# A change to a kernel

A Trainium2 kernel in Tile. Each change is traced through the code before it is run; then its result is given, and at the end why.

## The inputs

From the reference program:

~~~python
kernel_name = 'mk_adj_preln_d2_adj_512_122af1'
def setup_inputs(seed: int = 0):
    np.random.seed(seed)
    _w = jnp.asarray
    def _rec_inputs():
        import jax
        import jax.numpy as jnp
        _gk = jax.random.key(seed)
        x = -0.0002928 + 1 * jax.random.normal(jax.random.fold_in(_gk, 1), (3327, 512), jnp.float32)
        _a = jax.random.bernoulli(jax.random.fold_in(_gk, 2), 0.00480914, (3327, 3327))
        _a = jnp.logical_or(_a, jnp.swapaxes(_a, -1, -2))
        _a = jnp.logical_or(_a, jnp.eye(3327, dtype=bool))
        _af = _a.astype(jnp.float32)
        _af = _af * jax.random.uniform(jax.random.fold_in(_gk, 3), (3327, 3327), jnp.float32, 0.05, 5.41998)
        adj = _af
        return x, adj
    x, adj = _rec_inputs()
    def _L0_gnn_setup():
        import jax, jax.numpy as jnp
        import numpy as np
        N = 8192
        D = 512
        key = jax.random.key(seed)
        ks = jax.random.split(key, 6)
        s = 1.0 / np.sqrt(D)
        return {'x': jax.random.normal(ks[0], (N, D), jnp.float32), 'spatial_encoding': jax.random.normal(ks[1], (N, N), jnp.float32), 'edge_encoding': jax.random.normal(ks[2], (N, N), jnp.float32), 'Wq': jax.random.normal(ks[3], (D, D), jnp.float32) * s, 'bq': jnp.zeros((D,), jnp.float32), 'Wk': jax.random.normal(ks[4], (D, D), jnp.float32) * s, 'bk': jnp.zeros((D,), jnp.float32), 'Wv': jax.random.normal(ks[5], (D, D), jnp.float32) * s, 'bv': jnp.zeros((D,), jnp.float32)}
    _L0_gnn_all = _L0_gnn_setup()
    _L0_gnn_in = {k: v for k, v in _L0_gnn_all.items() if k in ('Wq', 'bq', 'Wk', 'bk', 'Wv', 'bv', )}
    del _L0_gnn_all
    def _L1_gnn_setup():
        import jax, jax.numpy as jnp
        import numpy as np
        N = 4096
        D_IN = 512
        D_OUT = 512
        key = jax.random.key(seed)
        k1, k2, k3 = jax.random.split(key, 3)
        X = jax.random.normal(k1, (N, D_IN), dtype=jnp.float32)
        A = jax.random.uniform(k2, (N, N), dtype=jnp.float32)
        W = jax.random.normal(k3, (D_OUT, D_IN), dtype=jnp.float32) * (1.0 / np.sqrt(D_IN))
        return {'X': X, 'A': A, 'W': W}
    _L1_gnn_all = _L1_gnn_setup()
    _L1_gnn_in = {k: v for k, v in _L1_gnn_all.items() if k in ('W', )}
    del _L1_gnn_all
    return {
        "x": x,
        "adj": adj,
        "L0_gnn_Wq": _L0_gnn_in["Wq"],
        "L0_gnn_bq": _L0_gnn_in["bq"],
        "L0_gnn_Wk": _L0_gnn_in["Wk"],
        "L0_gnn_bk": _L0_gnn_in["bk"],
        "L0_gnn_Wv": _L0_gnn_in["Wv"],
        "L0_gnn_bv": _L0_gnn_in["bv"],
        "L1_gnn_W": _L1_gnn_in["W"],
    }
~~~

## The kernel

This version passes the check below. Parts that the changes do not touch are left out, as marked.

~~~python
import itertools
import math
from contextlib import ExitStack, contextmanager
import concourse.bass as bass
import concourse.tile as tile
from concourse import mybir
from concourse.masks import make_identity
from concourse._compat import with_exitstack
F32 = mybir.dt.float32
AF = mybir.ActivationFunctionType
ALU = mybir.AluOpType
AX = mybir.AxisListType
P = 128
# ... lines 14 to 17 left out
ORDER = ("p5", "p1", "p6", "p7", "p2", "p3", "p4")
B_OF = {"p1": "B11", "p2": "B21", "p3": "B22", "p4": "T4", "p5": "T1", "p6": "T2", "p7": "T3"}
A_OF = {"p1": "A11", "p2": "A12", "p3": "S4", "p4": "A22", "p5": "S1", "p6": "S2", "p7": "S3"}
SUMS = ("S3", "S1", "S2", "S4")
HALF = 13
PAIRS = 6
# ... lines 24 to 44 left out
):
    nc = tc.nc
    NP, D = x.shape
    DC = D // P
    NT = NP // P
    scale = 1.0 / math.sqrt(D)
    E = D // 2
    arena = ctx.enter_context(tc.tile_pool(name="arena", bufs=1))
    banks = ctx.enter_context(tc.tile_pool(name="banks", bufs=1, space=bass.MemoryType.PSUM))
    def large(k, shape, name):
        return arena.tile(shape, F32, name=name, tag=f"large{k}")
    def mid(k, shape, name):
        return arena.tile(shape, F32, name=name, tag=f"mid{k}")
    def half(k, shape, name):
        return arena.tile(shape, F32, name=name, tag=f"half{k}")
    def bank(k, name):
        return banks.tile([P, BW], F32, name=name, tag=f"bank{k}")
    def ring(*slots):
        turn = itertools.cycle(slots)
# ... lines 64 to 68 left out
    def in_order(*engines):
        traced = nc.cur_bb.bb.instructions
        before = traced[-1]
        yield
        begin = next(k for k in reversed(range(len(traced))) if traced[k] is before) + 1
        last = {}
        for ins in traced[begin:]:
            if ins.engine in engines:
                if ins.engine in last:
                    tc.add_manual_dep(ins, last[ins.engine].name,
                                      mybir.DependencyInfo(mybir.DependencyClass.NoSync, mybir.DependencyReason.DATA),
                                      reason="in_order")
                last[ins.engine] = ins
    const = ctx.enter_context(tc.tile_pool(name="const", bufs=1))
    dram = ctx.enter_context(tc.tile_pool(name="dram", bufs=1, space=bass.MemoryType.DRAM))
# ... lines 84 to 105 left out
    rowd = [[dram.tile([P, D], F32, name=f"row{g}_{i}") for i in range(NT)] for g in range(3)]
    normd = {k: [dram.tile([1, 2 * 4 * P], F32, name=f"norm{m}_{k}") for m in range(2)] for k in range(4)}
    t2d = [[dram.tile([P, 4, P], F32, name=f"t2{g}_{t}") for t in range(PAIRS + 1)] for g in range(3)]
    def four_sums(o, g):
        yield nc.vector.tensor_add(o[:, 0:2], g[:, 0:4:3], g[:, 1:2].to_broadcast([P, 2, g.shape[-1]]))
        yield nc.vector.tensor_add(o[:, 2], o[:, 1], g[:, 0])
        yield nc.vector.tensor_add(o[:, 3], o[:, 2], g[:, 2])
    def four_differences(b, first=0):
        if first == 0:
            yield nc.vector.tensor_sub(b[4], b[0], b[1])
        yield nc.vector.tensor_add(b[5], b[3], b[4])
        yield nc.vector.tensor_sub(b[6], b[1], b[3])
        yield nc.vector.tensor_sub(b[7], b[2], b[5])
# ... lines 119 to 121 left out
    def norm(src, kept=None):
        st = small.tile([P, 6], F32, name="st")
        nc.vector.bn_stats(st, src)
        mv = small.tile([P, 2], F32, name="mv") if kept is None else kept
        nc.vector.bn_aggr(mv, st)
        ve = small.tile([P, 1], F32, name="ve")
        nc.vector.tensor_scalar(ve, mv[:, 1:2], EPS, None, op0=ALU.add)
        rstd = small.tile([P, 1], F32, name="rstd") if kept is None else kept[:, 1:2]
        nc.gpsimd.tensor_tensor(rstd, ve, mhalf, op=ALU.pow)
        def bias():
# ... lines 132 to 134 left out
        return rstd, bias
    PACKS = ((0, 4), (4, 3), (7, 3), (10, 3))
    TURN = (1, 2, 0, 3)
    A = {"m1": 0, "p2": 1, "p4": 2, "p5": 3, "p6": 4, "p7": 5, "p3": 6}
    B = {"m1": 0, "p2": 2, "p3": 3, "p5": 4, "p6": 5, "p7": 6, "p4": 7}
    hp = [large(k, [P, 7, 2, n * P], f"hp{k}") for k, (_, n) in enumerate(PACKS)]
    def h_of(t, product, c):
        k = next(k for k, (a, n) in enumerate(PACKS) if a <= t < a + n)
        o = (t - PACKS[k][0]) * P
        return hp[k][:, A[product], c, o : o + P]
    def psum_ring(*ks):
        turn = itertools.cycle(ks)
        return lambda name: bank(next(turn), name)
    x_bank, y_bank, z_bank, tp_bank = psum_ring(0, 1), psum_ring(2, 3), psum_ring(4, 5), psum_ring(6, 7)
    class Chain:
        before = None
        def __init__(self, product, first, more, last):
# ... lines 152 to 154 left out
            product(Z, "p5", True)
            first(3, Z, -1)
            product(X, "p2", True)
            more(0, X)
            product(Y, "p6", False)
            first(1, Y, -1)
            Chain.finish()
            product(Z, "p3", False)
            more(1, Z)
            product(Y, "p7", False)
            more(3, Y)
            def rest():
                product(Y, "p4", False)
                first(2, Y, 1)
                last()
            Chain.before = rest
# ... lines 171 to 186 left out
    for c in range(DC):
# ... lines 188 to 191 left out
        if c > 0:
            for (_, i), queue in zip(order[2 * c - 2 : 2 * c], (nc.sync, nc.scalar)):
# ... lines 194 to 198 left out
    idle = bank(5, "idle")
    for _ in range(8):
        nc.tensor.matmul(idle[:, :P], zero, zero, start=True, stop=True)
    def h_transposed(k, tp_bank=tp_bank):
        a, n = PACKS[k]
        for _, i in (o for o in order if o[0] == k):
            xt = first.pop(i) if i in first else load_x(i)
            rstd, bias = norm(xt)
            ht = n_ring([P, D], "ht")
            nc.scalar.activation(ht, xt, AF.Relu, bias=bias(), scale=rstd)
            nc.sync.dma_start(rowd[0][ROW[i]], ht)
# ... lines 210 to 219 left out
            yield
# ... lines 221 to 226 left out
    class Turned:
        def __init__(self, k):
# ... lines 229 to 231 left out
            for _, i in (o for o in order if o[0] == k):
                xt = load_x(i)
                rstd, bias = norm(xt, stats[:, :, i // HALF * n + i % HALF - a])
                ht = n_ring([P, D], "ht")
                nc.scalar.activation(ht, xt, AF.Relu, bias=bias(), scale=rstd)
                self.row = nc.sync.dma_start(rowd[0][ROW[i]], ht)
            self.stats = stats
        def turn(self):
            k, stats, n = self.k, self.stats, PACKS[self.k][1]
            pt, by_row = tp_bank("tp"), half(3, [P, P], "by_row")
            for m in range(2):
                nc.tensor.transpose(pt[: 2 * n, m * P : (m + 1) * P], stats[:, m], ident)
                rows = by_row[32 * m : 32 * m + 2 * n]
                nc.scalar.copy(rows, pt[: 2 * n, m * P : (m + 1) * P])
                nc.sync.dma_start(normd[k][m][0, : 2 * self.w].rearrange("(i p) -> i p", p=P), rows)
        def load(self):
# ... lines 248 to 250 left out
            for y, blocks in enumerate(((a11, a12), (self.other, a22))):
                c0 = ROW[y * HALF + PACKS[k][0]] * P
                xs = xT[:, c0 : c0 + w].rearrange("(z c p) e -> z p c e", z=2, p=P)
                for z, to in enumerate(blocks):
                    after(nc.sync.dma_start(to, xs[z]), self.row)
            self.norms = []
            for m in range(2):
                self.norms.append(half(m, [P, 2, BW], "norms")[:, :, :w])
                self.loaded = nc.sync.dma_start(
                    self.norms[m], normd[k][m][0:1, : 2 * w].rearrange("a (y e) -> a y e", y=2).to_broadcast([P, 2, w]))
        def parts(self):
            o, (a11, a12, a22, s1, s2, s3, s4) = self.other, (hp[self.k][:, j] for j in range(7))
            mean, by = ([e[:, y : y + 1].to_broadcast([P, 2, self.w]) for y in range(2)] for e in self.norms)
            nc.gpsimd.tensor_sub(a11, a11, mean[0])
            nc.gpsimd.tensor_sub(a12, a12, mean[0])
            def scaled(v, y):
                return nc.vector.scalar_tensor_tensor(v, v, 0.0, by[y], op0=ALU.max, op1=ALU.mult)
            yield nc.vector.tensor_sub(a22, a22, mean[1])
            yield scaled(a22, 1)
            yield nc.vector.tensor_sub(o, o, mean[1])
            yield scaled(o, 1)
            yield nc.vector.tensor_add(s1, a22, o)
            yield scaled(a11, 0)
            yield nc.vector.tensor_add(s2, s1, a11)
            yield scaled(a12, 0)
            yield nc.vector.tensor_add(s4, a12, s2)
            yield nc.vector.tensor_add(s3, a11, o)
    def project_q(k, beside=iter(()), late=0):
# ... lines 279 to 281 left out
        places = itertools.count()
        def place():
            if next(places) >= late:
                next(beside, None)
        def chain(o):
            def product(ps, name, start):
                for c in range(2):
                    nc.tensor.matmul(ps[:, :w], M[B[name]][:, c, o * P : (o + 1) * P], hp[k][:, A[name], c],
                                     start=start and c == 0, stop=c == 1, skip_group_check=True)
            def first(j, ps, sign):
                d = 2 * (j % 2) + o
                nc.scalar.activation(qs[j][:, o, :w], ps[:, :w], AF.Identity, bias=u[:, d : d + 1], scale=float(sign))
                place()
            def more(j, ps):
                nc.vector.tensor_add(qs[j][:, o, :w], qs[j][:, o, :w], ps[:, :w])
                place()
            def last():
# ... lines 299 to 305 left out
            Chain(product, first, more, last)
        for o in range(2):
            chain(o)
    ps = [bank(k, "mm") for k in range(DC)]
    begun = h_transposed(TURN[0], psum_ring(6, 7, 4, 5))
    weighed = half(12, [P, D], "weighed")
    for c in range(DC):
        if c == DC - 1:
            for _ in itertools.islice(begun, 4):
# ... lines 315 to 317 left out
        else:
            nc.vector.scalar_tensor_tensor(weighed, w_k[c // 2][:, c % 2], bq_sb[:, c : c + 1], weighed,
                                           op0=ALU.mult, op1=ALU.add)
# ... lines 321 to 323 left out
    for r in range(DC):
        for z in range(2):
            turned = -scale if r < 2 and z == 0 else scale
            nc.scalar.mul(M[2 * (r // 2) + z][:, r % 2], ps[r][:, z * E : (z + 1) * E], turned)
    nc.vector.scalar_tensor_tensor(M[4], M[0], -1.0, M[1], op0=ALU.mult, op1=ALU.subtract)
# ... lines 329 to 332 left out
    pu = bank(0, "pu")
    for r in range(DC):
        nc.tensor.matmul(pu[:, r : r + 1], weighed[:, r * P : (r + 1) * P], ones, start=True, stop=True)
    nc.vector.tensor_scalar(u, pu[:, :DC], scale, None, op0=ALU.mult)
# ... lines 337 to 344 left out
    with in_order(nc.vector.engine):
        parts = fourth.parts()
        project_q(TURN[2], parts, 4)
        for _ in parts:
# ... lines 349 to 365 left out
    def more_queries(n, qt):
        wd = Q[groups[n][0]]
        qt += [half(k, [P, 2, Q[0]], "qt")[:, :, :wd] for k in q_slots[n % 2][4:]]
        for _ in four_differences(qt):
            yield
        nc.scalar.mul(qt[0], qt[0], -1.0)
        yield
    def adjacency(s, q, t):
        wd, c = Q[s], q * Q[s]
        g = [take([P, 2, Q[0]], f"g{k}")[:, :, :wd] for k, take in enumerate(g_rings)]
# ... lines 376 to 380 left out
    class Pair:
# ... lines 382 to 386 left out
        def to(self, dst):
            return dst[self.s][self.t][:, :, self.c : self.c + self.wd]
        def sum_of_adjacency(self, m):
# ... lines 390 to 393 left out
            parts = ((0, 0), (0, 1)) if m == 0 else ((1, 1), (0, 1))
            nc.vector.tensor_add(o, *(g[k][:, y] for k, y in parts))
            for k, y in parts:
# ... lines 397 to 399 left out
            if m == 1:
                nc.sync.dma_start(self.to(sumd)[:, 0:2], self.o)
        def multiply(self, qt):
            wd, g = self.wd, self.g
            a = [g[0][:, 0], g[0][:, 1], g[1][:, 0], g[1][:, 1]]
            def product(ps, name, start):
                for k in range(2):
                    nc.tensor.matmul(ps[:, :wd], h_of(self.t, name, k), qt[B[name]][:, k], start=start and k == 0,
                                     stop=k == 1, skip_group_check=True)
            def first(n, ps, sign):
                nc.vector.scalar_tensor_tensor(a[n], a[n], 2.0, ps[:, :wd], op0=ALU.mult,
                                               op1=ALU.add if sign > 0 else ALU.subtract)
                if n == 2:
                    nc.scalar.activation(g[1], g[1], AF.Exp, **({"bias": pad} if self.t == HALF - 1 else {}))
                    nc.sync.dma_start(self.to(pd)[:, 0:2], g[1])
# ... lines 415 to 424 left out
        def s1(self):
            s1 = self.g[0][:, 1]
            nc.vector.tensor_add(s1, s1, self.g[1][:, 1])
            nc.sync.dma_start(self.to(pd)[:, 2:4], self.g[0])
        def s2(self):
            nc.vector.tensor_add(self.e[:, 1], self.g[0][:, 0], self.g[0][:, 1])
            nc.sync.dma_start(self.to(pd)[:, 4:6], self.e)
        def s4(self):
            self.last = fours[:, self.t % 2, : self.wd]
            nc.vector.tensor_add(self.last, self.e[:, 1], self.g[1][:, 0])
            nc.sync.dma_start(self.to(pd)[:, 6], self.last)
        def gather(self, m):
            if self.t == 0 and m == 0:
                Pair.acc = acc_ring([P, 2, Q[0]], "acc")[:, :, : self.wd]
            acc, new = Pair.acc, self.last if m else self.g[0][:, 1]
# ... lines 440 to 443 left out
        def total(self, m):
# ... lines 445 to 450 left out
            nc.vector.tensor_reduce(by_32[:, c0 : c0 + self.wd // 32],
                                    Pair.turned[:, m].rearrange("p (j e) -> p j e", e=32), axis=AX.X, op=ALU.add)
    pairs = {}
    fours = mid(12, [P, 2, Q[0]], "s4")
    steps = [(n, t) for n in range(len(groups)) for t in range(HALF)]
    def fetch(k):
        if k < len(steps):
            pairs[k] = Pair(*steps[k])
    def beside_of(k):
        def on(j, what, *args):
            if 0 <= j < len(steps):
                getattr(pairs[j], what)(*args)
        def difference():
            if k < len(steps) and steps[k][1] >= 6:
# ... lines 465 to 482 left out
    with in_order(*(e.engine for e in (nc.vector, nc.tensor, nc.gpsimd, nc.sync))):
        for k, (n, t) in enumerate(steps):
# ... lines 485 to 492 left out
        k = len(steps)
# ... lines 494 to 505 left out
    def place_totals():
        tiled = job_ring([P, P], "tiled")
        for k in range(P // 32):
            nc.vector.tensor_reduce(tiled[:, 32 * k : 32 * k + 32], ident.rearrange("p (a e) -> p e a", e=32), axis=AX.X, op=ALU.add)
        ps = bank(ROLE["p8"], "tot")[:, : 4 * NT]
        nc.tensor.matmul(ps, tiled, by_32, start=True, stop=True)
        ps = ps.rearrange("p (i a) -> p i a", a=4)
        for a in range(4):
            nc.scalar.copy(tot[32 * a : 32 * a + 32, :], ps[32 * a : 32 * a + 32, :, a])
    steps_of_scores = steps
    ROLE = {"p1": 0, "p6": 2, "p7": 4, "p5": 6, "p2": 7, "p3": 1, "p4": 5, "p8": 3}
    def seven():
        return {r: bank(ROLE[r], r) for r in ("p6", "p7", "p5", "p2", "p3", "p4", "p1")}
    verdict = []
    def judge():
        if N < NP:
            other = small.tile([P, 1], F32, name="other")
            nc.vector.tensor_sub(other, tot[:, NT - 2 : NT - 1], tot[:, NT - 1 :])
            nc.vector.scalar_tensor_tensor(tot[:, NT - 1 :], other, padding, tot[:, NT - 1 :], op0=ALU.mult, op1=ALU.add)
# ... lines 525 to 531 left out
        ps = bank(ROLE["p8"], "p8")
# ... lines 533 to 535 left out
        verdict.append(ps)
    def judged():
        ps, one = verdict[0], small.tile([1, 4], F32, name="one")
# ... lines 539 to 555 left out
    def prepare():
        wv_w1.append(weights(wvT))
        bvs.append(half(11, [P, D], "bv_sb"))
# ... lines 559 to 562 left out
    def prepared():
        nc.vector.reciprocal(rs, tot)
        nc.vector.tensor_scalar(dg, dg, 1.0, None, op0=ALU.add)
        nc.gpsimd.tensor_tensor(sd, dg, mh, op=ALU.pow)
        nc.scalar.mul(nsd, sd, -1.0)
    wv_w1 = []
    W, differences = [], []
    def other_weights():
        b11, b21, b22, t1, t2, t3 = blocks((11, 12, 13), "w1")
        b12, t4 = (mid(k, [P, 2, E], "w1") for k in (10, 11))
        W.extend((b11, b12, b21, b22, t1, t2, t3, t4))
# ... lines 574 to 577 left out
        differences.append(four_differences(W))
    def difference():
        next(differences[0])
    def turn_sign():
        nc.scalar.mul(W[0], W[0], -1.0)
    nsd = const.tile([P, NT], F32, name="nsd")
    parts = {}
    def view(k, j):
        if k not in parts:
            n = PACKS[k][1]
            parts[k] = large(k, [P, n, 4, Q[0]], f"part{k}")
        return parts[k][:, j]
    def turns(*views):
        turn = itertools.cycle(views)
# ... lines 592 to 597 left out
    now = [0]
    posted = []
    def post(dst, src):
        posted.append((now[0], lambda: nc.scalar.dma_start(dst, src)))
    def deliver(before):
        while posted and posted[0][0] < before:
            posted.pop(0)[1]()
    def set_up():
# ... lines 606 to 608 left out
            cts[s] = [[free.pop()[:, : H[s]] for d in range(DC)] for y in range(2)]
        cts["to"] = [free.pop() for k in range(2)]
    spare = [(mid, k) for k in range(10, 15)]
    job_ring = ring(*spare[2:], (half, 14))
    x_slots = [lambda k=k: view(2, 1).rearrange("p a w -> p (a w)")[:, k * D : (k + 1) * D] for k in range(3)]
    x_slots = itertools.cycle([*x_slots, lambda: mid(10, [P, D], "xt")])
    h_ring = ring((mid, 11))
    ts_slots = [lambda k=k: view(2, 1).rearrange("p a w -> p (a w)")[:, k * D : (k + 1) * D] for k in range(3)]
    ts_slots = itertools.cycle([*ts_slots, *(lambda k=k: mid(k, [P, D], "ts") for k in range(12, 15))])
    xr_slots = [lambda k=k: view(2, 1).rearrange("p a w -> p (a w)")[:, k * D : (k + 1) * D] for k in range(3)]
    xr_slots = itertools.cycle([*xr_slots, *(lambda f=f, k=k: f(k, [P, D], "xr") for f, k in (*spare[:3], (half, 14)))])
    out_ring = ring(*((half, k) for k in (11, 12, 13)), *spare[3:])
    xr_last = ring(*((half, k) for k in (4, 5, 6)))
    out_last = ring((half, 12), (half, 13), *spare[2:], (half, 14))
    def left(g, s, what, t):
        js = [HALF - 1] if t is None else [t, t + PAIRS]
        a = a_ring().rearrange("p a w -> p (a w)")[:, : len(js) * H[s]].rearrange("p (k w) -> p k w", k=len(js))
        diagonals = []
        for k, j in enumerate(js):
            if g == 0:
                nc.sync.dma_start(a[:, k], pd[s][j][:, E_AT[what], :])
                continue
            if what in SUMS:
                nc.sync.dma_start(a[:, k], sumd[s][j][:, SUMS.index(what), :])
                continue
            y, z = int(what[1]) - 1, int(what[2]) - 1
            r0, c0 = ROW[z * HALF + j] * P, STRIPS[s] * P + y * H[s]
            nc.sync.dma_start(a[:, k], adjT[r0 : r0 + P, c0 : c0 + H[s]])
            d = diagonal(a[:, k], r0, c0)
            if d:
                diagonals.append((a[:, k, d[0]], d[1]))
        return a.rearrange("p k (y w) -> p k y w", y=2), diagonals
    class Right:
        def __init__(self, g, r, t):
            self.g, self.r = g, r
            self.its = (HALF - 1,) if t is None else (t, t + PAIRS)
            self.n = len(self.its)
            self.t2 = t2d[g][PAIRS if t is None else t]
        def rows(self, dst, h, z):
            for k, i in enumerate(self.its):
                src = rowd[self.g][ROW[h * HALF + i]]
                nc.sync.dma_start(dst[:, k], src if z is None else src[:, z * E : (z + 1) * E])
        def load(self):
            n, r = self.n, self.r
            self.b = b_ring([P, 8, P], "b")
            self.own = self.b[:, 0 : 2 * n].rearrange("p (k z) e -> p k (z e)", k=n)
            if r in ("p5", "p6"):
                self.two = r_ring([P, 2, D], "rows")[:, :n]
                self.rows(self.two, 0, None)
            if r in ("p7", "p4"):
                self.one = r_ring([P, 2, E], "rows")[:, :n]
                if r == "p7":
                    self.rows(self.one, 1, 1)
                else:
                    nc.sync.dma_start(self.one, self.t2[:, 0 : 2 * n].rearrange("p (k z) e -> p k (z e)", k=n))
            if r != "p5":
                self.rows(self.own, *{"p1": (0, 0), "p6": (1, 1), "p7": (0, 1), "p2": (1, 0), "p3": (1, 1), "p4": (1, 0)}[r])
        def make(self):
            own, r = self.own, self.r
            if r == "p5":
                yield nc.vector.tensor_sub(own, self.two[:, :, 0:E], self.two[:, :, E:D])
            if r == "p6":
                yield nc.vector.tensor_add(own, own, self.two[:, :, 0:E])
                yield nc.vector.tensor_sub(own, own, self.two[:, :, E:D])
                post(self.t2[:, 0 : 2 * self.n], self.b[:, 0 : 2 * self.n])
            if r in ("p7", "p4"):
                yield nc.vector.tensor_sub(own, own, self.one)
            if self.n == 2:
                yield from four_differences([self.b[:, k] for k in range(8)])
# ... lines 678 to 683 stand in the diff
            for a, d in self.diagonals:
                yield nc.vector.tensor_add(a, a, d)
            if self.t is None:
                return
            self.o = o_ring3()[:, :, : Q[self.s]]
            yield from four_sums(self.o, self.a.rearrange("p k y w -> p (k y) w"))
        def multiply(self, ps):
            a, b, w = self.a, self.right.b, Q[self.s]
# ... lines 692 to 706 stand in the diff
            def region(y, z):
# ... lines 708 to 718 stand in the diff
            nc.scalar.copy(c11, p["p1"])
            nc.vector.tensor_sub(c22, p["p6"], c11)
            nc.vector.tensor_add(c21, c22, p["p7"])
            nc.vector.tensor_sub(c12, c22, p["p5"])
            nc.vector.tensor_sub(c22, c21, p["p5"])
            if self.last:
                for o, c, op in zip(self.parts(self.regions[2]), (c11, c12, c21, c22), (ALU.add, ALU.subtract, ALU.add, ALU.add)):
                    nc.vector.tensor_tensor(o, o, c, op=op)
        def rest(self, ps, names=("p2", "p3", "p4", "p8")):
            p = {k: ps[k][:, : self.width] for k in ("p2", "p3", "p4", "p8")}
            if self.last:
                for o, k in zip(self.parts(self.regions[2]), p):
                    if k in names:
# ... lines 732 to 753 stand in the diff
    class Job:
        def __init__(self, k, s, j):
            self.k, self.s, self.j = k, s, j
        def load(self):
            s, j, w = self.s, self.j, H[self.s]
            self.a, self.b = (job_ring([P, H[0]], "job")[:, :w] for _ in range(2))
            r0, c0 = ROW[self.k * HALF + j] * P, STRIPS[s] * P
            nc.sync.dma_start(self.a, sumd[s][j][:, 1 + self.k])
            nc.sync.dma_start(self.b, adjT[r0 : r0 + P, c0 : c0 + w])
            self.d = diagonal(self.b, r0, c0)
        def make(self):
            nc.vector.tensor_add(self.a, self.a, self.b)
            if self.d:
                nc.vector.tensor_add(self.a[:, self.d[0]], self.a[:, self.d[0]], self.d[1])
            post(sumd[self.s][self.j][:, 2 + self.k], self.a)
    def times_weights(i, w):
        s, y, k = where(i)
        ps = bank(ROLE["p8"], "p8")
        for d in range(DC):
            nc.tensor.matmul(ps, cts[s][y][d][:, k * P : (k + 1) * P], w[d], start=d == 0, stop=d == DC - 1)
        return ps
    xts = {}
    def attend_load(i):
        xts[i] = next(x_slots)()
        nc.scalar.dma_start(xts[i], x[i * P : (i + 1) * P])
    def attend(i):
        xt, ps = xts[i], times_weights(i, wv_w1[0])
        nc.vector.scalar_tensor_tensor(xt, ps, rs[:, i : i + 1], xt, op0=ALU.mult, op1=ALU.add)
        nc.vector.tensor_add(xt, xt, bvs[0])
# ... lines 783 to 791 stand in the diff
    AFTER = ((0, 0), (0, 2), (0, 4), (0, 6), (1, 1), (1, 3), (1, 5))
    class Temp:
        def __init__(self, *its):
            self.its = its
        def blocks(self):
            return [[cts[s][y][2 * z + c][:, k * P : (k + 1) * P] for c in range(2)]
                    for s, y, k in map(where, self.its) for z in range(2)]
        def sums(self):
            a11, a12, a21, a22 = self.blocks()
            self.o = half(14, [P, 4, 2, P], "rows")
            for k, x, y in ((1, a21, a22), (2, None, a11), (3, None, a12), (0, a11, a21)):
                for c in range(2):
                    yield nc.vector.tensor_add(self.o[:, k, c], self.o[:, {2: 1, 3: 2}[k], c] if x is None else x[c], y[c])
        def product(self, j):
            name, h, new, n, sign = PARTS[j]
            if j == 0:
                self.ps = bank(ROLE["p8"], "pw").rearrange("p (k e) -> p k e", k=2)
                self.to = [next(ts_slots)() for _ in self.its]
            left, ps = {"m1": 0, "p2": 1, "p4": 3}.get(name), self.ps[:, h]
            for c in range(2):
                a = self.o[:, {"p7": 0, "p5": 1, "p6": 2, "p3": 3}[name], c] if left is None else self.blocks()[left][c]
                nc.tensor.matmul(ps, a, W[B[name]][:, c], start=new and c == 0, stop=c == 1, skip_group_check=True)
            i = self.its[n // 2]
            to, by = self.to[n // 2][:, n % 2 * E : (n % 2 + 1) * E], (sd if sign > 0 else nsd)[:, i : i + 1]
            if name in ("p2", "p5", "p6", "p4"):
                nc.scalar.mul(to, ps, by)
            else:
                nc.vector.scalar_tensor_tensor(to, ps, by, to, op0=ALU.mult, op1=ALU.add)
            if j == len(PARTS) - 1:
                for i, ts in zip(self.its, self.to):
                    post(rowd[2][i], ts)
    xrs = {}
    def finish_load(i, z=(0, 1)):
        c0, c1 = z[0] * E, (z[-1] + 1) * E
        xrs[i] = next(xr_slots)()
        nc.scalar.dma_start(xrs[i][:, c0:c1], x1d[i][:, c0:c1])
    def last_load(i):
        xr = xr_last([P, 2, E], "xr")
        for k in range(2):
            xrs[i + k] = xr[:, k]
            nc.scalar.dma_start(xr[:, k], x1d[i + k][:, 0:E])
    def turned(i, z, spot):
        s, y, k = where(i)
        pt = bank(spot, "pt")
        for d in range(z[0] * DC // 2, (z[-1] + 1) * DC // 2):
            nc.tensor.transpose(pt[:, d * P : (d + 1) * P], cts[s][y][d][:, k * P : (k + 1) * P], ident)
        return pt
    turned_last = {}
    def turn_last(i):
        turned_last[i] = turned(i, (0,), LAST[i - 20])
    LAST = tuple(ROLE[p] for p in ("p6", "p7", "p5", "p2", "p3", "p1"))
    def finish(i, z=(0, 1), spot=None, queue=nc.scalar):
        c0, c1 = z[0] * E, (z[-1] + 1) * E
        xr = xrs[i]
        pt = turned(i, z, ROLE["p8"]) if spot is None else turned_last[i]
        o = (out_ring if spot is None else out_last)([P, D], "r")
        nc.scalar.activation(o[:, c0:c1], pt[:, c0:c1], AF.Relu, scale=sd[:, i : i + 1])
        nc.vector.tensor_add(o[:, c0:c1], o[:, c0:c1], xr[:, c0:c1])
        posted.append((now[0], lambda: queue.dma_start(out[i * P : (i + 1) * P, c0:c1], o[:, c0:c1])))
    every = (*range(PAIRS), None)
    rights = {(g, r, t): Right(g, r, t) for g in range(3) for r in ORDER for t in every}
    steps = [Step(g, r, s, t, rights[g, r, t]) for g in range(3) for r in ORDER for s in range(2) for t in every]
    between = {}
    def number_of(g, r, s, t):
        return ((g * len(ORDER) + r) * 2 + s) * len(every) + t
    def at(k, what, *args):
        between.setdefault(k, []).append((what, args))
    early = []
    for g in range(3):
        for n, r in enumerate(ORDER):
            for t, e in enumerate(every):
                k = number_of(g, n, 0, t)
                rh = rights[g, r, e]
                for what, when in ((rh.load, k - 5), (rh.make, k - 3)):
                    if when < 0:
                        early.append(what)
# ... lines 868 to 871 left out
    for n, job in enumerate(jobs):
# ... lines 873 to 875 left out
    def rows(g, k, i, *z):
        if g == 0:
            at(k - 2, attend_load, i)
            at(k, attend, i)
            at(k + 1, attended, i)
        else:
            at(k - 2, finish_load, i, *z)
            at(k, finish, i, *z)
    k = number_of(0, 5, 1, 2)
    for i in ROW:
        if steps[k].t is None:
            k += 1
        rows(0, k, i)
        k += 1
    inserted, sums_of = {}, {}
    k = number_of(1, 5, 1, 2)
    for n in range(0, NT, 2):
        if steps[k].t is None:
            k += 1
        w = Temp(*ROW[n : n + 2])
        sums_of[k] = w.sums
        for j, (later, m) in enumerate(AFTER):
            inserted.setdefault((k + later, m), []).append((w, j))
        k += 2
    within = {}
    for (n, s, t), its in {
        (5, 1, 1): (0,), (5, 1, 2): (1,), (5, 1, 3): (2,), (5, 1, 4): (3,), (5, 1, 5): (4,),
        (6, 0, 1): (5,), (6, 0, 2): (6, 14), (6, 0, 3): (15, 16), (6, 0, 4): (17, 18),
        (6, 1, 1): (19, 7), (6, 1, 2): (8, 9), (6, 1, 3): (10, 11), (6, 1, 4): (12, 13),
    }.items():
        for i, when in zip(its, (between, within)):
            if i is not None:
                k = number_of(2, n, s, t)
                at(k - 2, finish_load, i)
                when.setdefault(k, []).append((finish, (i,)))
    for t, i in enumerate(range(20, NT)):
        rows(2, number_of(2, 4, 0, t + 2), i, (1,))
    for n, i in enumerate(range(20, NT, 2)):
        at(number_of(2, 6, 1, 2) + n, last_load, i)
    for k, what in ((1, totals), (3, place_totals), (2, prepare), (6, prepared), (8, judge), (9, judged)):
        at(k, what)
    k = number_of(1, 4, 0, 0)
    at(k, other_weights)
    for n in range(4):
        at(k + 3 + n, difference)
    at(k + 8, turn_sign)
    for k in range(3):
        steps[k].load()
    for what in early:
        for _ in what() or ():
            pass
    for k in range(2):
        for _ in steps[k].sums():
            pass
    banks_of, gathers = {}, {}
    resting = []
    waiting = []
    def flow(tasks):
        for what, args in tasks:
            yield from what(*args) or (None,)
    def first_of(parts):
        while parts:
            for _ in parts[0]:
                yield
            parts.pop(0)
    def do(part, n=None):
        for _ in itertools.islice(part, n):
            pass
    def run(k):
        step, now[0] = steps[k], k
        if k + 3 < len(steps):
            steps[k + 3].load()
        if step.t == 0:
# ... lines 949 to 962 stand in the diff
            do(sums_of.pop(k)())
        for j, _ in enumerate(itertools.chain((None,), step.multiply(banks_of))):
            for w, n in inserted.get((k, j), ()):
                w.product(n)
            if j == 4 and t == PAIRS - 1 and gatherer.last:
                gatherer.first(banks_of)
            for what, args in within.get(k, ()) if j == 4 else ():
                what(*args)
            if j == 2 and k in sums_of:
                sums = sums_of.pop(k)()
                do(sums, 4)
                waiting.insert(1, sums)
            elif weighs and j > 0:
# ... lines 976 to 981 stand in the diff
                for n, names in enumerate((("p2", "p3"), ("p4", "p8"))):
                    gatherer.rest(banks_of, names)
# ... lines 984 to 998 stand in the diff
        elif resting:
            waiting.append(resting.pop(0))
            added += 1
        waiting.append(flow([(what, args) for what, args in between.get(k, ()) if "load" not in what.__name__]))
        if (k + 1, 0) not in inserted and (k + 1, 1) not in inserted:
            do(first_of(waiting))
        while len(waiting) > added:
            do(waiting.pop(0))
    with in_order(*(e.engine for e in (nc.vector, nc.tensor, nc.gpsimd, nc.scalar, nc.sync))):
        for k in range(len(steps)):
            run(k)
        deliver(len(steps))
        now[0] = len(steps)
        for n, i in enumerate(range(20, NT)):
            finish(i, (0,), LAST[n], nc.scalar if n % 2 else nc.sync)
        deliver(len(steps) + 1)
    return flags[0]
@with_exitstack
def general_kernel(
    ctx: ExitStack,
    tc: tile.TileContext,
    x: bass.AP,
    adj: bass.AP,
    adjT: bass.AP,
    wq: bass.AP,
    wk: bass.AP,
    wvT: bass.AP,
    bq: bass.AP,
    bv: bass.AP,
    w1T: bass.AP,
    out: bass.AP,
):
    nc = tc.nc
    N, D = x.shape
    DC = D // P
    NT = (N + P - 1) // P
    NB = (N + BW - 1) // BW
    TB = BW // P
    scale = 1.0 / math.sqrt(D)
    def rows(i):
        return min(P, N - i * P)
    def width(b):
        return min(BW, N - b * BW)
    def tiles_of(b):
        return range(b * TB, min(NT, (b + 1) * TB))
    def pieces(n):
        m = n - n % 16
        return [(0, m), (m, n)] if m and m < n else [(0, n)]
    def load(dst, src, n):
        for a, z in pieces(n):
            nc.sync.dma_start(dst[a:z], src[a:z])
    def store(dst, src, n):
        for a, z in pieces(n):
            nc.sync.dma_start(dst[a:z], src[a:z])
    const = ctx.enter_context(tc.tile_pool(name="const", bufs=1))
    held = ctx.enter_context(tc.tile_pool(name="held", bufs=1))
    work = ctx.enter_context(tc.tile_pool(name="work", bufs=2))
    psum = ctx.enter_context(tc.tile_pool(name="psum", bufs=2, space=bass.MemoryType.PSUM))
    dram = ctx.enter_context(tc.tile_pool(name="dram", bufs=1, space=bass.MemoryType.DRAM))
    ident = const.tile([P, P], F32, name="ident")
    make_identity(nc, ident)
    mhalf = const.tile([P, 1], F32, name="mhalf")
    nc.vector.memset(mhalf, -0.5)
    bq_sb = const.tile([P, DC], F32, name="bq_sb")
    nc.sync.dma_start(bq_sb, bq)
    qh = [held.tile([P, DC, TB * P if b < NB - 1 else len(tiles_of(b)) * P], F32, name=f"qh{b}")
          for b in range(NB)]
    def h1(i):
        b, t = divmod(i, TB)
        return qh[b][: rows(i), :, t * P : (t + 1) * P]
    x1d = [dram.tile([rows(i), D], F32, name=f"x1d{i}") for i in range(NT)]
    def layernorm(dst, src, n):
# ... lines 1071 to 1075 left out
        nc.vector.tensor_scalar(ve[:n], mv[:n, 1:2], EPS, None, op0=ALU.add)
        rstd = work.tile([P, 1], F32, name="rstd")
        nc.gpsimd.tensor_tensor(rstd[:n], ve[:n], mhalf[:n], op=ALU.pow)
        nc.vector.tensor_scalar(dst, src, mv[:n, 0:1], rstd[:n], op0=ALU.subtract, op1=ALU.mult)
    with tc.tile_pool(name="kv", bufs=1) as kv:
        hT = [kv.tile([P, DC, width(b)], F32, name=f"hT{b}") for b in range(NB)]
        v = [kv.tile([P, D], F32, name=f"v{i}") for i in range(NT)]
        with tc.tile_pool(name="proj", bufs=1) as proj:
            def load_x(i):
                xt = proj.tile([P, D], F32, name="xt", bufs=4)
                load(xt, x[i * P : i * P + rows(i)], rows(i))
# ... lines 1087 to 1111 left out
            def h_transposed(b):
                for i in tiles_of(b):
                    n, t = rows(i), i % TB
# ... lines 1115 to 1119 left out
                    nc.scalar.activation(hT[b][:, :, t * P : t * P + n], pt[:, :, :n], AF.Relu)
            def project(b):
                wd = width(b)
                for o in range(DC):
# ... lines 1124 to 1127 left out
                    nc.vector.tensor_scalar(qh[b][:, o, :wd], ps[:, :wd], u[:, o : o + 1], scale / 2,
                                            op0=ALU.add, op1=ALU.mult)
                for i in tiles_of(b):
                    n, t = rows(i), i % TB
# ... lines 1132 to 1146 left out
        def scores(i):
            n = rows(i)
# ... lines 1149 to 1151 left out
            for c in range(NB):
                wd = width(c)
                s = sp.tile([P, BW], F32, name="s")
                load(s[:n, :wd], adj[i * P : i * P + n, c * BW : c * BW + wd], n)
                ch.append(s)
            xt = work.tile([P, D], F32, name="xr")
            load(xt[:n], x[i * P : i * P + n], n)
            for c in range(NB):
                wd = width(c)
# ... lines 1161 to 1164 left out
                nc.vector.tensor_tensor_reduce(ch[c][:n, :wd], ch[c][:n, :wd], ps[:n, :wd], 2.0, LOWEST,
                                               op0=ALU.add, op1=ALU.max, accum_out=mx[:n, c : c + 1])
# ... lines 1167 to 1169 left out
            for c in range(NB):
                wd = width(c)
                nc.scalar.activation(ch[c][:n, :wd], ch[c][:n, :wd], AF.Exp, bias=nmx[:n],
# ... lines 1173 to 1178 left out
        def transposed(i, c):
            n = rows(i)
            pt = psum.tile([P, TB, P], F32, name="tp")
            sb = work.tile([P, TB, P], F32, name="pT", bufs=3)
            full = width(c) // P
            for k, j in enumerate(tiles_of(c)):
                m = rows(j)
# ... lines 1186 to 1188 left out
            if full < len(tiles_of(c)):
                m = width(c) - full * P
                cp(sb[:m, full, :n], pt[:m, full, :n])
            return sb
        def attend(i):
            n = rows(i)
# ... lines 1195 to 1197 left out
            for c in range(NB):
                now = sb
                if c + 1 < NB:
                    sb = transposed(i, c + 1)
                for k, j in enumerate(tiles_of(c)):
                    m = rows(j)
                    nc.tensor.matmul(ps[:n], now[:m, k, :n], v[j][:m], start=j == 0, stop=j == NT - 1)
            nc.vector.scalar_tensor_tensor(xt[:n], ps[:n], rs[:n], xt[:n], op0=ALU.mult, op1=ALU.add)
# ... lines 1206 to 1208 left out
            nc.scalar.activation(h1(i), y[:n].rearrange("p (c e) -> p c e", c=DC), AF.Relu)
# ... lines 1210 to 1216 left out
    with tc.tile_pool(name="conv", bufs=1) as conv:
# ... lines 1218 to 1222 left out
        def chunk(j, b, diagonal):
            m, wd = rows(j), width(b)
# ... lines 1225 to 1236 left out
        def temp(b, axt):
            for i in tiles_of(b):
                n, t = rows(i), i % TB
# ... lines 1240 to 1244 left out
        waiting = None
        for b in range(NB):
            wd = width(b)
            acc = [psum.tile([P, BW], F32, name="mm", bufs=4) for _ in range(DC)]
            for j in range(NT):
                m = rows(j)
                a = chunk(j, b, True)
                for d in range(DC):
                    nc.tensor.matmul(acc[d][:, :wd], h1(j)[:, d, :], a[:m, :wd],
# ... lines 1254 to 1261 left out
        for b in range(NB):
# ... lines 1263 to 1265 left out
            for i in its:
                xr = conv.tile([P, D], F32, name="x1", bufs=8)
                load(xr, x1d[i], rows(i))
                res.append(xr)
            for j in range(NT):
                m = rows(j)
                a = chunk(j, b, False)
                for t, i in enumerate(its):
                    n = rows(i)
# ... lines 1275 to 1279 left out
            for t, i in enumerate(its):
                n = rows(i)
                r = conv.tile([P, D], F32, name="r", bufs=4)
                nc.scalar.activation(r[:n], acc[t][:n], AF.Relu, scale=sd[i][:n])
                nc.vector.tensor_add(r[:n], r[:n], res[t][:n])
                store(out[i * P : i * P + n], r[:n], n)
def kernel(x, adj, L0_gnn_Wq, L0_gnn_bq, L0_gnn_Wk, L0_gnn_bk, L0_gnn_Wv, L0_gnn_bv, L1_gnn_W):
# ... lines 1287 to 1315 left out
    for name, a in ins.items():
        arrays[f"in_{name}_dram"] = a
        args.append(nc.dram_tensor(f"in_{name}_dram", a.shape, mybir.dt.from_np(a.dtype), kind="ExternalInput").ap())
    out = nc.dram_tensor("out_dram", ins["x"].shape, F32, kind="ExternalOutput").ap()
    with tile.TileContext(nc) as tc:
        with tc.tile_pool(name="flag", bufs=1) as flag:
            bad = flag.tile([1, 1], mybir.dt.int32, name="bad")
            x_in, xT_in, adj_in, *rest = args
            n = x.shape[0]
            with tc.If(graph_layers_kernel(tc, x_in, xT_in, *rest, out, bad, n) > 0):
                general_kernel(tc, x_in[:n], adj_in, *rest, out[:n])
    r = run_bass_kernel_spmd(nc, [arrays], core_ids=[0])
    return r.results[0]["out_dram"][:n]
~~~

## The check

Each version is built for the chip and then run in the instruction-level simulator with its race detector on. The run must end, and the outputs must be finite and agree with the reference within bounds. A version can fail by a data race, a semaphore race, a deadlock, NaN or inf, wrong values, a read of memory that it has not written, or a refusal by the build. The simulator fills memory that was never written with NaN and refuses most reads of bytes that still belong to an earlier tile. Tile gives a tile its slot at its first write; tiles of one tag take their slots in the order in which the code first writes them, while other ready work may be reordered; a deadlock over slots is found when the kernel is built.

## Change 1, to the kernel above

~~~diff
--- before.py
+++ after.py
@@ -678,6 +678,7 @@
     class Step:
         def __init__(self, g, r, s, t, right):
             self.g, self.r, self.s, self.t, self.right = g, r, s, t, right
+            self.seeded = seeded(r, s) and (g, r, s) != (2, ORDER[-1], 1)
         def load(self):
             self.a, self.diagonals = left(self.g, self.s, A_OF[self.r], self.t)
         def sums(self):
@@ -692,15 +693,20 @@
             if self.t is None:
                 for k, (y, z) in enumerate(((0, 0), (0, 1), (1, 0), (1, 1))):
                     yield nc.tensor.matmul(ps[("p2", "p3", "p4", "p8")[k]][:, :w], b[:, z], a[:, 0, y],
-                                           start=k == 3, stop=True)
+                                           start=k == 3 and not self.seeded, stop=True, skip_group_check=True)
                 return
             o, first = self.o, [("p1", 0, a[:, 0, 0])]
             seven = [("p6", 5, o[:, 2]), ("p7", 6, o[:, 0]), ("p5", 4, o[:, 1]),
                      ("p2", 2, a[:, 1, 0]), ("p3", 3, o[:, 3]), ("p4", 7, a[:, 1, 1])]
             for r, i, m in seven + first if self.t == 0 else first + seven:
-                yield nc.tensor.matmul(ps[r][:, :w], b[:, i], m, start=self.t == 0,
-                                       stop=self.t == PAIRS - 1 and r in ("p1", "p5", "p6", "p7"))
+                adds = r in ("p2", "p3", "p4") and self.seeded
+                yield nc.tensor.matmul(ps[r][:, :w], b[:, i], m, start=self.t == 0 and not adds,
+                                       stop=self.t == PAIRS - 1 and r in ("p1", "p5", "p6", "p7"), skip_group_check=True)
     flags = []
+    SEEDED = {"p6": (0, -1.0), "p7": (1, 1.0), "p2": (0, 1.0), "p3": (1, 1.0), "p4": (2, 1.0)}
+    def seeded(r, s):
+        return r in SEEDED and (r, s) != ("p6", 0)
+    INTO = {"p6": 1, "p7": 2, "p2": 0, "p3": 1, "p4": 2}
     class Gather:
         def __init__(self, r, s, last):
             ct, hw, qw = cts[s], H[s], Q[s]
@@ -708,11 +714,17 @@
                 return [ct[y][2 * z + k] for k in range(2)]
             self.r, self.last, self.place = r, last, {"p5": (1, 1), "p1": (0, 0)}.get(r)
             self.to = region(*self.place) if self.place else [cts["to"][k][:, :hw] for k in range(2)]
-            self.width = qw
+            self.width, self.seeded = qw, seeded(r, s) and not last
             self.spots = ((0, slice(0, qw)), (1, slice(0, qw)), (0, slice(qw, hw)), (1, slice(qw, hw)))
             self.regions = [region(y, z) for y in range(2) for z in range(2)]
         def parts(self, of):
             return [of[k][:, w] for k, w in self.spots]
+        def seed(self, ps, names):
+            if self.seeded:
+                j, sign = SEEDED[self.r]
+                for k, c in zip(("p2", "p3", "p4", "p8"), self.parts(self.regions[j])):
+                    if k in names:
+                        nc.scalar.mul(ps[k][:, : self.width], c, sign)
         def first(self, ps):
             p = {k: ps[k][:, : self.width] for k in ("p1", "p6", "p7", "p5")}
             c11, c12, c21, c22 = self.parts(self.to)
@@ -732,22 +744,18 @@
                         nc.vector.tensor_add(o, o, p[k])
                 return
             c11, c12, c21, c22 = self.parts(self.to)
-            nc.vector.tensor_add(c11, c11, p["p2"])
-            nc.vector.tensor_sub(c12, p["p3"], c12)
-            nc.vector.tensor_add(c21, c21, p["p4"])
-            nc.vector.tensor_add(c22, c22, p["p8"])
+            o11, o12, o21, o22 = self.parts(self.regions[INTO[self.r]]) if self.r in INTO else (c11, c12, c21, c22)
+            for k, o, c in zip(p, (o11, o12, o21, o22), (c11, c12, c21, c22)):
+                if k in names:
+                    nc.vector.tensor_tensor(o, p[k], c, op=ALU.subtract if k == "p3" else ALU.add)
         def settle(self):
             r11, r12, r21, r22 = self.regions
-            for k, to in enumerate(self.to):
-                if self.r == "p6":
-                    yield nc.vector.tensor_sub(r12[k], to, r11[k])
-                elif self.r == "p7":
-                    yield nc.vector.tensor_add(r21[k], to, r12[k])
+            for k in range(2):
+                if self.r == "p6" and not self.seeded:
+                    yield nc.vector.tensor_sub(r12[k], r12[k], r11[k])
+                if self.r == "p7":
                     yield nc.vector.tensor_sub(r12[k], r22[k], r12[k])
                     yield nc.vector.tensor_sub(r22[k], r21[k], r22[k])
-                elif not self.place and not self.last:
-                    t = {"p2": r11, "p3": r12, "p4": r21}[self.r]
-                    yield nc.vector.tensor_add(t[k], t[k], to)
     def where(i):
         s = int(i >= STRIPS[1])
         return (s, *divmod(i - STRIPS[s], HT[s]))
@@ -783,9 +791,11 @@
         post(x1d[i], xt)
         normed[i] = norm(xt)
     def attended(i):
-        h1 = h_ring([P, D], "h1")
-        nc.scalar.activation(h1, xts[i], AF.Relu, bias=normed[i][1](), scale=normed[i][0])
-        nc.scalar.dma_start(rowd[1][i], h1)
+        h1, bias = h_ring([P, D], "h1"), normed[i][1]()
+        def rows():
+            nc.scalar.activation(h1, xts[i], AF.Relu, bias=bias, scale=normed[i][0])
+            nc.scalar.dma_start(rowd[1][i], h1)
+        posted.append((now[0], rows))
     normed = {}
     PARTS = (("p2", 1, True, 0, 1), ("m1", 0, True, 0, -1), ("p5", 1, False, 3, -1), ("p6", 0, False, 1, -1),
              ("p3", 1, False, 1, 1), ("p7", 0, False, 3, 1), ("p4", 0, False, 2, 1))
@@ -949,14 +959,13 @@
             banks_of.update(seven())
         if not cts:
             set_up()
-        if step.t is None:
-            banks_of["p8"] = bank(ROLE["p1"], "p8")
         t = step.t
         for what, args in between.get(k, ()):
             if "load" in what.__name__:
                 what(*args)
-        if t == PAIRS - 1:
-            gathers[step.r, step.s] = Gather(step.r, step.s, k == len(steps) - 2)
+        if t == 0:
+            gathers[step.r, step.s] = Gather(step.r, step.s, k == len(steps) - len(every))
+            gathers[step.r, step.s].seed(banks_of, ("p2", "p3", "p4"))
         gatherer = gathers.get((step.r, step.s))
         weighs = any((k, j) in inserted for j in range(7))
         if k in sums_of and not waiting:
@@ -976,6 +985,8 @@
                 do(first_of(waiting), 2)
         deliver(k)
         if t is None:
+            if not gatherer.last:
+                gatherer.rest(banks_of, ("p2", "p3", "p4"))
             do(first_of(waiting))
             if gatherer.last:
                 flags.append(nc.values_load(bad, min_val=0, max_val=1))
@@ -984,15 +995,18 @@
                     for i in range(20 + 3 * n, 23 + 3 * n):
                         turn_last(i)
             else:
-                gatherer.rest(banks_of)
+                gatherer.rest(banks_of, ("p8",))
         added = 2 + (t is None)
         waiting.append(steps[k + 2].sums() if k + 2 < len(steps) else iter(()))
         if t == PAIRS - 1 and not gatherer.last:
             do(first_of(waiting))
             gatherer.first(banks_of)
+        if t == PAIRS - 1:
+            banks_of["p8"] = bank(ROLE["p1"], "p8")
+            gatherer.seed(banks_of, ("p8",))
         if t is None and gatherer.r == "p7":
             settle = gatherer.settle()
-            resting.extend((itertools.islice(settle, 3), settle))
+            resting.extend((itertools.islice(settle, 2), settle))
             added -= 1
         elif t is None:
             waiting.append(gatherer.settle())
~~~

### Trace

**1. The hunks, in order.**
- `Step.__init__`: new field `self.seeded`.
- `multiply`: `start` becomes false for p2, p3, p4 and p8 when seeded. It touches banks 7, 1, 5 and 0.
- `SEEDED`, `seeded`, `INTO`: new tables.
- `Gather.__init__`, `seed`: ScalarE writes region parts into those banks.
- `rest`: writes to `regions[INTO[r]]`, filtered by `names`.
- `settle`: only p6 unseeded (2 ops) and p7 (4 ops) remain.
- `attended`: the activation and the store into `rowd[1][i]` move into a closure appended to `posted`. It touches `h1` (tag mid11) and `xts[i]` (slices of `view(2, 1)`, and mid10).
- `run`: p8's bank is taken at t = 5, the Gather is made at t = 0 and seeds there, `rest` is split, and the islice goes from 3 to 2.

**2. Written-bits under the seeds.** By the Trainium skill's PSUM page, ScalarE writes neither set nor clear the bits, and a matmul without `first_mm` overwrites where a bit is clear. Are all columns set? `HT` is left out. The stop widths are `Q[0]` for s = 0 and `Q[1]` for s = 1, and tiles are shaped with `Q[0]`, the larger. The p1 group at s = 1 starts with `start=True` and leaves only `Q[1]` columns set. The p6 group at s = 0 is exempt by `(r, s) != ("p6", 0)`, so it starts with `start=True` at width `Q[0]` and sets them all. From there to p4 no start touches banks 7, 1 or 5: `ROLE["p8"]` = 3 serves `times_weights`, `Temp`, `judge` and `finish`. In the next layer p5 starts afresh. The seeds there are kept.

**3. Bank 0, p8.** The p1 matmuls of the same (r, s) use `start=self.t == 0` at the same width `w`, so their columns are set when the p8 seed is added to. Unseeded groups still start at `k == 3`. The last group (2, p4, 1) is excluded both in `Step` and by `not last`; its t = 0 step is number 294 - 7 = 287, which equals `len(steps) - len(every)`. Consistent.

**4. Slot order of the banks.** The seed at t = 0 is the first write of the new p2, p3 and p4 tiles. The previous tiles are last read by `gatherer.rest(banks_of, ("p2", "p3", "p4"))` at t None of the preceding step, emitted earlier. For bank 0, `gatherer.first` (reader of p1) precedes `bank(ROLE["p1"], "p8")`, and `rest(..., ("p8",))` precedes the next `seven()` write. No cycle here.

**5. Algebra.** For p6 at s = 1 the seed is -r11 and r12 = to - r11, as before. At s = 0 r12 = to, then `tensor_sub(r12, r12, r11)`. For p7 the seed is r12 and r21 = to + r12, and its settle has four ops, split 2 and 2. p2, p3 and p4 seed their own region. The p3 product keeps its subtraction: (p3 + seed) - c12 equals the old quadrant plus the seed. p5 and p1 have no `INTO` and fall back to `self.to`. Each source region is finished before its seed: p6's settle at s = 0 is queued at its t None step, and p7 at s = 0 begins seven steps later. Closed.

**6. `attended` in time.** What does the delay by `posted` do to the buffer that the activation reads? The flow of `between` runs at the end of `run(k)`. In layer 0 `(k + 1, 0)` is never in `inserted`, whose keys begin at number_of(1, 5, 1, 2) = 177, so `do(first_of(waiting))` drains everything. With `attend` at step k, `attended` runs at the end of step k+1 with `now[0]` = k+1. `deliver(k+1)` has already run, so the closure waits for `deliver(k+2)`, which comes after `multiply` of step k+2.

The loads come first in a step: `if "load" in what.__name__: what(*args)` stands before `multiply`. A row attended at step k+4 loads at step k+2. `x_slots` is a cycle of four: three slices of `view(2, 1)`, then a new tile `mid(10, ...)`. So a row four places later in steps without a gap loads into the same place at the start of step k+2, before the closure is emitted.

**7. Row numbers by hand.** `k = number_of(0, 5, 1, 2)` = 11·7 + 2 = 79. The steps with `t is None` are 83, 90, 97 and 104.
- Rows 0 to 3 (places in `ROW`): steps 79 to 82.
- Rows 4 to 9: steps 84 to 89.
- Rows 10 to 15: steps 91 to 96.
- Rows 16 to 21: steps 98 to 103.
- Rows 22 to 25: steps 105 to 108.

Row 0 and row 4: row 4 loads at 82, and row 0's closure is delivered at 81. Fine. Row 4 and row 8 (cycle index 0): row 8 is at 88 and loads at 86, while row 4's closure (posted at 85) is delivered in step 86, after the load. The slice of `view(2, 1)` is rewritten in place, so row 4's activation would read row 8's raw x: wrong values.

**8. The mid10 case.** Cycle index 3 belongs to rows 3, 7, 11, 15, 19 and 23.
- Row 3 at 82, closure delivered at 84; row 7 at 87 loads at 85. Fine.
- Row 7, closure delivered at 89; row 11 at 92 loads at 90. Fine.
- Row 11 at 92: `attended` at the end of 93, delivered in 94. Row 15 at 96 loads at 94, before `multiply`. This one collides.

At step 94 `nc.scalar.dma_start(xts[i], x[...])` is the first write of a new tile with tag mid10 in an arena with `bufs=1`. It needs the slot of row 11's tile, released only after all accessors, among them `nc.scalar.activation(h1, xts[i], AF.Relu, ...)`. That activation is emitted later in step 94 on the same engine. The loop stands under `in_order(... nc.scalar ...)`, which adds a dependency from each ScalarE-issued instruction to the preceding one. The activation must therefore follow the load, and the load must wait for the activation.

**9. Could something break that cycle?** An earlier `deliver` would. `run` calls it only as `deliver(k)` after the multiply loop, and its test `posted[0][0] < before` keeps an entry of 93 out of any call in step 93. Reordering by the scheduler is barred by the chain of `add_manual_dep`. In the version before, the activation was emitted at the end of step 93, ahead of the load. The cycle is present on every schedule.

**10. `h1` and the rest of the closure.** The mid11 ring has one slot. Closures are delivered in order, each activation with its own store, so first writes of `h1` keep their order. `bias` is computed at once. No further fault there.

**11. Weighing.** The seeds, their bits and the new `settle` hold. The moved activation fails in two ways: wrong rows through the `view(2, 1)` slices (from row 4), and a slot cycle on mid10 at step 94. The cycle is met while the kernel is built, before any value is computed, so the forecast is a deadlock over the slot of mid10.

Verdict before the run: it deadlocks (chance of passing: 4 in 100).

### Result

The version deadlocked.

~~~text
DeadlockException: Deadlock detected!
Tile xt_5875 (needed by I-5876, InstDMACopy from kernel.py::786) is waiting for a slot of tag 'mid10' of pool 'arena' (bufs=1); all of that tag's slots are held by xt_5730.
Tile job_6005 (needed by I-6007, InstDMACopy from kernel.py::769) is waiting for a slot of tag 'mid13' of pool 'arena' (bufs=1); all of that tag's slots are held by job_5759.
If the tiles on a line above must be live at the same time, raise bufs= for their tag or give some of them another tag.
  line 1334, in kernel: with tile.TileContext(nc) as tc:
~~~

## Trying a fix

Steps 7 and 8 of the trace found this fault. At kernel.py::786, I-5876 loads row 15 into xt_5875 and needs mid10 from row 11's xt_5730, whose activation is posted behind that load. The mid13 line, job_6005 behind job_5759, is likely a consequence of the blocked ScalarE queue.

~~~diff
--- before.py
+++ after.py
@@ -886,5 +886,5 @@
     def rows(g, k, i, *z):
         if g == 0:
-            at(k - 2, attend_load, i)
+            at(k - 1, attend_load, i)
             at(k, attend, i)
             at(k + 1, attended, i)
~~~

A row attended at k has its closure delivered in step k+2. The next user of its place is attended at k+4 or later, so it now loads at k+3 or later. This clears both mid10 and the view(2, 1) slices, and row 15 loads at 95 after delivery in 94. The load still precedes attend, and no buffer is added. The remaining risk is a fault in the seeds or in a left-out line that the deadlock hid. Chance of passing: 80 in 100.

The patched version passed the check.

The run confirms that loading one step later removes the deadlock; the patched version was not run on a chip. The patch cures the fault for the check, for `mid10` and for the `view(2, 1)` slices alike, and keeps the posted activation. It gives up a step of lead: `attend_load` now comes one step before `attend`, not two. The link drawn to the `mid13` line stays a likely reading, which the run does not isolate.

## Why change 1 failed

The rule is that a tile's slot in a pool with `bufs=1` passes on only after the last access to the tile that holds it, and that `in_order` chains the instructions of one engine in the order of emission. A last read emitted after the next load on that engine closes a cycle. Before the change, `attended` emitted the activation at the end of step k+1, ahead of the loads of step k+2.

On a chip. The build stops while the instructions are being ordered, so no program exists and nothing reaches a chip.

The trace in hindsight. The forecast was right: steps 8 and 9 decided it, with step 7's row numbers. One count is false. Step 5 says "p7 at s = 0 begins seven steps later", but p6's s = 0 group ends at step 34 and p7's begins at 42, eight steps later; its conclusion stands. Step 2 leans on left-out widths. Step 7's overwritten `view(2, 1)` slices follow from the code, but the build stopped before any value was computed. In the patched version those loads come after the activation too. Its pass settles, for the check, the doubts about seeds, written-bits and `settle`.

To carry over. When a read of a rotating buffer is moved into a delayed queue, recount the step in which it is emitted against the load that reuses that place, at the spots where the rows run without a gap. Under `in_order`, a load that needs a single-slot tag closes a cycle when it is emitted before the last read of the tile holding that slot and both are issued from the same chained engine.
